# A change to a kernel

A Trainium2 kernel in raw Bass. Each change is traced through the code before it is run; then its result is given, and at the end why.

## The inputs

From the reference program:

~~~python
kernel_name = 'mk_xattn_ffn_d1_seqx_r8_fb1ef3'
~~~

The reference program's inputs, by name, type and shape:

~~~text
x: float32 [16, 128, 128]
ctx_1024: float32 [16, 128, 128]
mask_BxS2_if1: int32 [16, 128]
L0_xattn_Wq: float32 [128, 128]
L0_xattn_Wk: float32 [128, 128]
L0_xattn_Wv: float32 [128, 128]
L0_xattn_Wo: float32 [128, 128]
L0_ffn_wg: float32 [8, 128]
L0_ffn_w1: float32 [8, 256, 128]
L0_ffn_w3: float32 [8, 256, 128]
L0_ffn_w2: float32 [8, 128, 256]
~~~

## The kernel

This version passes the check below. Parts that the changes do not touch are left out, as marked.

~~~python
from contextlib import ExitStack
import numpy as np
import concourse.bass as bass
from concourse import mybir
F32 = mybir.dt.float32
F32R = mybir.dt.float32r
I32 = mybir.dt.int32
ALU = mybir.AluOpType
ACT = mybir.ActivationFunctionType
X = mybir.AxisListType.X
P = 128
B, S, D = 16, 128, 128
H, HD = 16, 8
NG, NJ = 4, 4
R = 32
QB = 4
NQ = B // QB
T = QB * S
E, I = 8, 256
NB = E * I // P
SCALE = float(HD) ** -0.5
NEG = -1.0e9 / SCALE
EPS = 1e-5
SH = 3
CT = 128
ROUTED = 2 * (NQ - 1) * T
FULL_TILES = (ROUTED - E * (CT - 1) + CT - 1) // CT
FIRST_TILES = (ROUTED - E) // CT + E
NT = (2 * B * S - E) // CT + E
NTS = (FULL_TILES, NT - FULL_TILES)
NC = B * S // CT
REG = B * S + CT
RW = D + 1
PAIRS = 2 * B * S
IN_RANGE = "counts are at most the capacity of a region, and the table ends in a minimum with the last row or expert"
XR, GR, YR = 15, 3, 14
def split_constant(v):
    bits = np.float32(v).view(np.uint32)
    hi = np.uint32(bits & np.uint32(0xFFFFF000)).view(np.float32)
    return float(hi), float(np.float32(np.float32(v) - hi))
C_ID, C_CQ, C_CK, C_ONE, C_HEAD, C_BATCH, C_LOW, C_BIAS = 0, 128, 129, 130, 132, 148, 152, 216
C_TRI, C_ALL, C_BASE, C_FULL, C_UPTO, C_IDS, C_STEP, C_TILE = 344, 472, 600, 608, 632, 888, 888 + 2 * B, 904 + 2 * B
C_N = C_TILE + NT
C_PAD, C_END = C_N, C_N + RW
# ... lines 45 to 76 left out
WORK_BANKS, STACK_BANKS = (6, 7), (0, 1, 6, 7)
EARLY_FILLS = {4: [("x2T", 0)], 6: [("lg", 0)], 10: [("rk", 0)], 12: [("x2T", 1)], 14: [("lg", 1)], 18: [("rk", 1)]}
LAST_FILLS = {2: [("x2T", 2)], 4: [("lg", 2)], 7: [("rk", 2)], 8: [("cn", 0)]}
WEIGHT_STEPS = {0: [0, 1], 2: [2, 3], 3: [4], 4: [5], 8: [6], 9: [7], 12: [8], 14: [9], 16: [10], 17: [11]}
END_FILLS = [("x2T", NQ - 1), ("lg", NQ - 1), ("rk", NQ - 1), ("cn", 1)]
def last_fills(tick):
    return LAST_FILLS.get(tick, [])
# ... lines 84 to 108 left out
STACKS = [(0, 0), (1, 0), (1, 1), (1, 2), (1, 3), (0, 1), (0, 2), (0, 3)]
NS = len(STACKS)
def stacks(u):
    return sorted(STACKS, reverse=True, key=lambda s: s[0]) if u == 0 else STACKS
def program(nc, x, ctx_in, mask, Wq, Wk, Wv, Wo, wg, w1, w3, w2, consts, xg, ys, out):
    slot, bank_of, turn, uses = slot_order()
    with ExitStack() as stack:
        def sb(name, shape, dt=F32):
            return stack.enter_context(nc.sbuf_tensor(name, shape, dt))
        def sem(name):
            return stack.enter_context(nc.semaphore(name))
# ... lines 120 to 148 left out
        step = sb("step", [P, 2 * E])
# ... lines 150 to 153 left out
        stats = sb("stats", [P, QB, 6])
        mv = sb("mv", [P, 2 * NQ, QB, 2])
        ve = sb("ve", [P, QB])
        rstd = sb("rstd", [P, 2 * NQ, QB])
        halves = sb("halves", [P, QB])
        x_hi = sb("x_hi", [P, T], F32R)
        x_lo = sb("x_lo", [P, T], F32R)
        ck_hi = sb("ck_hi", [P, T], F32R)
        ck_lo = sb("ck_lo", [P, T], F32R)
        cT = sb("cT", [P, T])
        ck = sb("ck", [P, T])
        st_hi = sb("st_hi", [P, SH, T], F32R)
        st = sb("st", [P, 2, 2, NG, T], F32R)
        bd = sb("bd", [P, 6, NG * NJ * P], F32R)
        m_neg = sb("m_neg", [P, QB * H])
        m_hi = sb("m_hi", [P, QB * H], F32R)
        m_hl = sb("m_hl", [P, 2, QB * H])
        mT = sb("mT", [P, P])
        m_bd = sb("m_bd", [P, H, P], F32R)
        unused = sb("unused", [P, 1])
        big = sb("big", [P, 4, 2048])
        oT = w_nat[:, :, :].rearrange("p (k a) d -> p k (a d)", k=2)
        rz = sb("rz", [P, H])
        on = sb("on", [P, P])
        onT = sb("onT", [P, P])
        lg = sb("lg", [P, QB, E])
        lsum = sb("lsum", [P, QB])
        sel = sb("sel", [P, QB, E])
        dif = sb("dif", [P, QB, E])
        rank = sb("rank", [P, QB, E])
        th = sb("th", [P, QB, E])
        ew = sb("ew", [P, QB, E])
        raw13 = sb("raw13", [P, 2, NB * P])
        prob = [big[:, k, :].rearrange("p (h q) -> p h q", h=H) for k in range(2)]
        va = [big[:, 2 + k, 0:QB * H * R].rearrange("p (m r) -> p m r", r=R) for k in range(2)]
        def bd_slot(k, n):
            return bd[:, 3 * (1 - k) + n % 3, :].rearrange("p (g j q) -> p g j q", g=NG, j=NJ)
        wt = bd[:, :, :].rearrange("p w (k c) -> p w k c", k=NB)
        w3_lo = st[:, 0, 1, :, :].rearrange("p g (m c) -> p (g m) c", c=P)
        wt_hi = [wt[:, 0], wt[:, 2], wt[:, 4]]
        wt_lo = [wt[:, 1], w3_lo, wt[:, 5]]
        raw = [raw13[:, 0, :], raw13[:, 1, :], ctx_all[:, :, :].rearrange("p b d -> p (b d)")]
        def sent_rows(q):
            if q == 2:
                return st_hi[:, :, :].bitcast(F32).rearrange("p s t -> p (s t)")[:, 0:2 * QB * RW].rearrange("p (b k c) -> p b k c", b=QB, k=2)
            return rows2[:, q % 3, :, :, :]
        x2s = [cT, ck]
        def routing_scratch(q):
            gt, eq = (x2s[q % 2][:, k * QB * E * E:(k + 1) * QB * E * E].rearrange("p (b e f) -> p b e f", b=QB, e=E) for k in range(2))
            return gt, eq
        line = m_hl[:, :, :].rearrange("p a m -> p (a m)")
        got = raw13[:, :, :].rearrange("p k (b d) -> p k b d", b=B)
        o_sb = ctx_all
        ctxT = ctx_all[:, :, :].rearrange("p (u b) d -> p u (b d)", u=NQ)
        flat = st[:, :, :, :, :].rearrange("p a b g t -> p (a b g) t")
        g_hi = [flat[:, 8 + k, 0:I] for k in range(GR)]
        g_lo = [flat[:, 11 + k, 0:I] for k in range(GR)]
        t_hi = [flat[:, 14, k * CT:(k + 1) * CT] for k in range(2)]
        t_lo = [flat[:, 15, k * CT:(k + 1) * CT] for k in range(2)]
        space = big[:, :, :].rearrange("p a t -> p (a t)")
        sil = [space[:, k * I:(k + 1) * I] for k in range(2)]
        gg = [space[:, (2 + k) * I:(3 + k) * I] for k in range(2)]
        y_sb = [space[:, 2048 + k * D:2048 + (k + 1) * D] for k in range(YR)]
        acc = [space[:, 4 * I + k * D:4 * I + (k + 1) * D] for k in range(2)]
        xt = [space[:, 4096 + k * RW:4096 + (k + 1) * RW] for k in range(XR)]
        bank = [stack.enter_context(nc.psum_tensor(f"bank{k}", [P, 512], F32)) for k in range(8)]
        def work_bank(name):
            return bank[bank_of[name]]
        s1 = bank[0:4]
        s2 = [bank[2], bank[3]]
        ob = [bank[4], bank[5]]
        def s1_ring(u):
            return 2 if u else 4
        hb = [bank[0], bank[1]]
# ... lines 228 to 263 left out
        kbd_ready = [sem(f"kbd_ready{k}") for k in range(3)]
        qbd_ready = [sem(f"qbd_ready{k}") for k in range(3)]
        s1_full, max_done = sem("s1_full"), sem("max_done")
        mhl_ready = sem("mhl_ready")
        first_half = sem("first_half")
# ... lines 269 to 277 left out
        sil_ready, gg_ready = sem("sil_ready"), sem("gg_ready")
        ghi_ready, glo_ready = sem("ghi_ready"), sem("glo_ready")
        down_done = sem("down_done")
        ysb_ready = sem("ysb_ready")
        def into_sbuf(name):
            return work_taken[bank_of[name]]
        def taken(engine, name):
            engine.wait_ge(into_sbuf(name), turn[name] + 1)
        def stacks_in(engine, u, is_k):
            for k, (kind, _) in enumerate(stacks(u)):
                if kind == is_k:
                    taken(engine, ("st", u, k))
        def diagonal_in(engine, k, n):
            engine.wait_ge((kbd_ready if k else qbd_ready)[n % 3], 16 * NJ * (n // 3 + 1) - (32 if k and n % 3 == 0 else 0))
            if k and n == 0:
                engine.wait_ge(first_half, 32)
        x_d = x.rearrange("(u b) s d -> u s b d", b=QB)
        out_d = out.rearrange("(u b) s d -> u s b d", b=QB)
        mask_d = mask.rearrange("(u b) s -> u (b s)", b=QB)
        def stack_columns(ws):
            heads = ws[:, :, :, :].rearrange("p k g (j r) -> p (k g j) r", j=NJ)
            return heads[:, :, 0:3 * HD].rearrange("p h (t d) -> p h t d", t=3)
        def three_times(w):
            return w.rearrange("p k (h d) -> p (k h) d", d=HD).unsqueeze(2).to_broadcast([P, 2 * H, 3, HD])
        block = stack.enter_context(nc.Block())
        @block.sync
        def _(sp):
            def load(u):
                sp.dma_start(x_all[:, QB * u:QB * (u + 1), :], x_d[u]).then_inc(in_x[u], 16)
                sp.dma_start(ctxT[:, u, :], ctx_in[u]).then_inc(in_ctx[u], 16)
# ... lines 308 to 311 left out
            sp.wait_ge(in_ctx[0], 16)
            for u in range(1, NQ):
                load(u)
            for k, w in enumerate((w1, w3)):
                sp.dma_start(raw[k], w).then_inc(in_w13, 16)
            def block_diagonal(k, n):
                u, b = divmod(n, QB)
                stacks_in(sp, u, k)
                if n >= 3:
                    sp.wait_ge(s1_full if k else s2_full, NG * (n - 2))
                else:
                    sp.wait_ge(bd_cleared, 3 if k else 6)
                for j in range(2 if k and n == 0 else NJ):
                    rows = slice(R * j, R * (j + 1))
                    sp.dma_start(bd_slot(k, n)[rows, :, j, :].bitcast(F32), st[rows, u % 2, k, :, b * S:(b + 1) * S].bitcast(F32)
                                 ).then_inc((kbd_ready if k else qbd_ready)[n % 3], 16)
            for u in range(NQ + 1):
                if u == NQ:
                    sp.wait_ge(work_full, slot["V", NQ - 1] + 1)
                    sp.wait_ge(ck_ready, NQ)
                    sp.dma_start(raw[2], w2).then_inc(in_w2, 16)
                for k, b in ((1, 0), (1, 1), (1, 2), (0, 3), (1, 3)):
                    if k and u < NQ:
                        block_diagonal(1, QB * u + b)
                    if not k and u >= 1:
                        block_diagonal(0, QB * (u - 1) + b)
                if u < NQ:
                    block_diagonal(0, QB * u)
                    block_diagonal(0, QB * u + 1)
                    block_diagonal(0, QB * u + 2)
            def fill_pads():
                sp.wait_ge(pad_ready, 1)
                sp.dma_start(xg[E * REG:E * REG + CT, :], consts[:, C_PAD:C_PAD + RW]).then_inc(padded, 16)
                _, at = nc.values_load_multi_w_load_instructions(pad[0:1, :], [mybir.EngineType.SP], min_val=0, max_val=E * REG - CT,
                                                                 skip_runtime_bounds_check_because=IN_RANGE)
                for row in at:
                    sp.dma_start(xg[bass.ds(row, CT), :], consts[:, C_PAD:C_PAD + RW]).then_inc(padded, 16)
            def open_phase(f):
                if f:
                    fill_pads()
                sp.wait_ge(tab_ready, f + 1)
                _, at = nc.values_load_multi_w_load_instructions(tab[0:1, 0, NTS[0] * f:NTS[0] * f + NTS[f]], [mybir.EngineType.SP],
                                                                 min_val=0, max_val=E * REG, skip_runtime_bounds_check_because=IN_RANGE)
                for q in (range(3) if f == 0 else range(3, NQ)):
                    for k in range(2):
                        sp.wait_ge(sent[q][k], 16 * QB)
                if f:
                    sp.wait_ge(padded, 16 * (E + 1))
                return list(at)
            rows = open_phase(0)
            sp.wait_ge(o_full, 3 * QB)
            for n in range(NT):
                if n == NTS[0]:
                    rows += open_phase(1)
                if n >= XR:
                    sp.wait_ge(t_full, n - XR + 1)
                    sp.wait_ge(ysb_out[(n - XR) % YR], 16 * ((n - XR) // YR + 1))
                sp.dma_start(xt[n % XR], xg[bass.ds(rows[n], CT), :]).then_inc(in_t[n % XR], 16)
            def results_back(count):
                for k in range(YR):
                    sp.wait_ge(ysb_out[k], 16 * ((count - 1 - k) // YR + 1))
# ... lines 373 to 394 left out
        def _(pe):
            def columns(first, last):
                pe.wait_ge(tab_ready, 1 if first < NTS[0] else 2)
                _, at = nc.values_load_multi_w_load_instructions(tab[0:1, 1, first:last], [mybir.EngineType.PE],
                                                                 min_val=0, max_val=(E - 1) * I, skip_runtime_bounds_check_because=IN_RANGE)
                return list(at)
            col = []
            def claim(name):
                if turn[name]:
                    pe.wait_ge(into_sbuf(name), turn[name])
                return work_bank(name)
            def split_product(o, w_parts, m_parts, extra=None):
                pairs = [(w_parts[0], m_parts[0]), (w_parts[0], m_parts[1]), (w_parts[1], m_parts[0])]
                if extra is not None:
                    pairs.append(extra)
                for k, (w, m) in enumerate(pairs):
                    last = nc.tensor.matmul(o, w, m, start=(k == 0), stop=(k == len(pairs) - 1))
                return last
            def transpose4(name, pieces):
                o = claim(name)
                for k, piece in enumerate(pieces):
                    last = nc.tensor.transpose(o[0:piece.shape[1], P * k:P * k + piece.shape[0]], piece,
                                               ident[0:piece.shape[0], 0:piece.shape[0]])
                last.then_inc(work_full, 1)
            pe.wait_ge(in_c, 16)
            def heads_by_query(n):
                pe.wait_ge(oT_ready, n + 1)
                for half in range(2):
                    last = nc.tensor.transpose(ob[n % 2][:, (2 + half) * P:(3 + half) * P], oT[:, n % 2, half * P:(half + 1) * P], ident)
                last.then_inc(oq_full, 1)
            def heads_by_dim(n):
                pe.wait_ge(on_ready, n + 1)
                nc.tensor.transpose(ob[n % 2][:, 0:P], on[:, :], ident).then_inc(on_full, 1)
            def project_out(n):
                pe.wait_ge(onT_ready, n + 1)
                if n == 0:
                    pe.wait_ge(in_wo, 16)
                nc.tensor.matmul(ob[n % 2][:, P:2 * P], onT[:, :], wo_s[:, :], start=True, stop=True).then_inc(y_full, 1)
            def fill(name):
                kind, q = name
# ... lines 435 to 452 left out
                if kind == "cn":
                    o = claim(name)
                    nc.tensor.matmul(o[:, 0:E], cst[:, C_ALL:C_ALL + P], cum[:, QB * 3 if q == 0 else B, :], start=True, stop=True).then_inc(work_full, 1)
            def transpose_tokens(u):
                pe.wait_ge(xn_ready, QB * (u + 1))
                transpose4(("xT", u), [xn[:, b, :] for b in range(QB)])
            def transpose_maxima(u):
                pe.wait_ge(mhl_ready, u + 1)
                transpose4(("MT", u), [m_hl[:, :, :].rearrange("p a m -> p (a m)")])
            def context_values(u):
                o = claim(("V", u))
                pe.wait_ge(in_ctx[u], 16)
                if u == 0:
                    pe.wait_ge(in_wv, 16)
                for b in range(QB):
                    last = nc.tensor.matmul(o[:, b * D:(b + 1) * D], ctxT[:, u, b * S:(b + 1) * S], wvT[:, :], start=True, stop=True)
                last.then_inc(work_full, 1)
# ... lines 470 to 506 left out
            def values(n):
                if n >= 2:
                    pe.wait_ge(x2_done, n - 1)
                if n % QB == 0:
                    taken(pe, ("V", n // QB))
                for half in range(2):
                    pe.wait_ge(prob_ready, NG * n + 2 * half + 2)
                    for i in range(2):
                        for j in range(NJ):
                            last = nc.tensor.matmul(ob[n % 2][R * j:R * (j + 1), half * P:(half + 1) * P],
                                                    va[(n // QB) % 2][:, ((n % QB) * 4 + half * 2 + i) * NJ + j, :],
                                                    prob[n % 2][:, NJ * (2 * half + i) + j, :], start=(i == 0), stop=(i == 1),
                                                    tile_position=(0, R * j))
                last.then_inc(o_full, 1)
            context_values(0)
            transpose_tokens(0)
            for u in range(NQ + 1):
                front(u)
                for b in range(QB + 1):
                    for g in range(NG):
                        if u >= 1 and b < QB:
                            n = QB * (u - 1) + b
                            k = NG * n + g
                            if g == 0:
                                diagonal_in(pe, 0, n)
                            if k >= 2:
                                pe.wait_ge(prob_ready, k - 1)
                            if k == 0:
                                pe.wait_ge(setup_ready, 3)
                            if b == 0:
                                pe.wait_ge(mbd_ready, NG * (u - 1) + g + 1)
                            nc.tensor.matmul(s2[k % 2][:, :], ones_b[:, b, :],
                                             m_bd[:, NJ * g:NJ * (g + 1), :].rearrange("p h q -> p (h q)"),
                                             start=True, stop=False)
                            nc.tensor.matmul(s2[k % 2][:, :], st[:, (u - 1) % 2, 1, g, b * S:(b + 1) * S],
                                             bd_slot(0, n)[:, g, :, :].rearrange("p j q -> p (j q)"),
                                             start=False, stop=True).then_inc(s2_full, 1)
                        if u < NQ and b >= 1:
                            n = QB * u + b - 1
                            k = NG * n + g
                            if g == 0:
                                if b == 1:
                                    stacks_in(pe, u, 0)
                                    stacks_in(pe, u, 1)
                                diagonal_in(pe, 1, n)
                            if k >= s1_ring(u):
                                pe.wait_ge(max_done, k - s1_ring(u) + 1)
                            nc.tensor.matmul(s1[k % s1_ring(u)][:, :], st[:, u % 2, 0, g, (b - 1) * S:b * S],
                                             bd_slot(1, n)[:, g, :, :].rearrange("p j q -> p (j q)"),
                                             start=True, stop=True).then_inc(s1_full, 1)
                        if u >= 1 and b >= 1 and g == 1:
                            values(QB * (u - 1) + b - 1)
                        if u >= 1 and b >= 2 and g < 3:
                            (heads_by_query, heads_by_dim, project_out)[g](QB * (u - 1) + b - 2)
                        if (b, g) == (4, 0) and u + 1 < NQ:
                            transpose_tokens(u + 1)
                        if u + 1 == NQ:
                            for name in EARLY_FILLS.get(NG * b + g, []):
                                fill(name)
                        if u == NQ:
                            for name in last_fills(NG * b + g):
# ... lines 568 to 572 left out
            def turn_tile(n):
                pe.wait_ge(in_t[n % XR], 16 * (n // XR + 1))
                if n >= 2:
                    pe.wait_ge(tlo_ready, n - 1)
                nc.tensor.transpose(tb[n % 2], xt[n % XR][:, 0:D], ident).then_inc(t_full, 1)
            first_high = bd[:, 0:3:2, :]
            first_low = [wt_lo[k].rearrange("p k c -> p (k c)") for k in range(2)]
            second = bd[:, 4:6, :]
            def hidden(n):
                pe.wait_ge(tlo_ready, n + 1)
                if n >= 2:
                    pe.wait_ge(gg_ready, n - 1)
                h = hb[n % 2]
                both = h[:, :].rearrange("p (k i) -> p k i", k=2)
                nc.tensor.matmul(both, t_lo[n % 2], first_high[:, :, bass.ds(col[n], I)], start=True, stop=False)
                nc.tensor.matmul(both, t_hi[n % 2], first_high[:, :, bass.ds(col[n], I)], start=False, stop=False)
                for k in range(2):
                    last = nc.tensor.matmul(h[:, k * I:(k + 1) * I], t_hi[n % 2], first_low[k][:, bass.ds(col[n], I)],
                                            start=False, stop=(k == 1))
                last.then_inc(h_full, 1)
            def turn_hidden(n):
                pe.wait_ge(gg_ready, n + 1)
                if n >= 2:
                    pe.wait_ge(glo_ready, n - 1)
                for c in range(2):
                    last = nc.tensor.transpose(gb[n % 2][:, c * P:(c + 1) * P], gg[n % 2][:, c * P:(c + 1) * P], ident)
                last.then_inc(gT_full, 1)
            def down(n):
                pe.wait_ge(glo_ready, n + 1)
                if n == 0:
                    pe.wait_ge(x2_done, B)
                else:
                    pe.wait_ge(ysb_ready, n)
                o = yb[:, 0:2 * D].rearrange("p (k d) -> p k d", k=2)
                for c in range(2):
                    w = second[:, :, bass.ds(col[n] + c * P, D)]
                    nc.tensor.matmul(o, g_hi[n % GR][:, c * P:(c + 1) * P], w, start=(c == 0), stop=False)
                    last = nc.tensor.matmul(o, g_lo[n % GR][:, c * P:(c + 1) * P], w, start=False, stop=(c == 1))
                last.then_inc(down_done, 1)
# ... lines 612 to 641 left out
        def _(act):
            def copy(o, i):
                return nc.scalar.activation(o, i, ACT.Copy)
            def full(name):
                act.wait_ge(work_full, slot[name] + 1)
# ... lines 647 to 650 left out
            def clear_diagonal(k):
                act.wait_ge(in_c, 16)
                nc.scalar.activation(bd[:, k, :], cst[:, C_ID:C_ID + 1].to_broadcast([P, NG * NJ * P]), ACT.Copy, scale=0.0
                                     ).then_inc(bd_cleared, 1)
# ... lines 655 to 659 left out
            def take_heads(n):
                act.wait_ge(o_full, n + 1)
                if n >= 2:
                    act.wait_ge(oq_full, n - 1)
                copy(oT[:, n % 2, :], ob[n % 2][:, 0:2 * P]).then_inc(oT_ready, 1)
            def take_normalised(n):
                act.wait_ge(on_full, n + 1)
                if n:
                    act.wait_ge(y_full, n)
                copy(onT[:, :], ob[n % 2][:, 0:P]).then_inc(onT_ready, 1)
            def take_weights(k):
                if k == 0:
                    act.wait_ge(in_w13, 32)
                    act.wait_ge(s1_full, NG * B)
                if k == NB // 2:
                    act.wait_ge(in_w2, 16)
                    act.wait_ge(s2_full, NG * (B - 2))
                copy(wt_hi[k // 4][:, 4 * (k % 4):4 * (k % 4) + 4, :].rearrange("p k c -> p (k c)"),
                     raw[k // 4][:, 512 * (k % 4):512 * (k % 4 + 1)]).then_inc(whi_ready, 1)
            def prepare(q):
                full(("x2T", q))
                if q >= 2:
                    act.wait_ge(work_full, slot["lg", q - 2] + 1)
                    act.wait_ge(rows_ready, q - 1)
                copy(x2s[q % 2][:, :], work_bank(("x2T", q))[:, :]).then_inc(into_sbuf(("x2T", q)), 1)
            def squash(q):
                act.wait_ge(dif_ready, q + 1)
                nc.scalar.activation(th[:, :, :], dif[:, :, :], ACT.Tanh, scale=0.5).then_inc(th_ready, 1)
            def next_tokens(u, step):
                if step == 1 and u < NQ:
                    full(("xT", u))
                    copy(x_hi[:, :], work_bank(("xT", u))[:, :]).then_inc(xhi_ready, 1)
                if step == 3 and u < NQ:
                    act.wait_ge(ck_ready, u + 1)
                    copy(ck_hi[:, :], ck[:, :]).then_inc(ckhi_ready, 1)
# ... lines 695 to 697 left out
            for u in range(NQ + 1):
# ... lines 699 to 701 left out
                if u < NQ:
# ... lines 703 to 709 left out
                    for i in range(2):
                        last = copy(dst[:, :, i, :, HD * i:HD * (i + 1)], src[:, :, i, :, :])
                    last.then_inc(into_sbuf(("V", u)), 1)
                    for k, (is_k, g) in enumerate(stacks(u)):
                        if k == 2 and u >= 2:
# ... lines 715 to 729 left out
                for b in range(QB + 1 if u else 0):
                    for g in range(NG):
# ... lines 732 to 748 left out
                        if b < QB:
# ... lines 750 to 754 left out
                            nc.scalar.activation(prob[n % 2][:, NJ * g:NJ * (g + 1), :].rearrange("p h q -> p (h q)"),
                                                 s2[k % 2][:, :], ACT.Exp, scale=SCALE).then_inc(prob_ready, 1)
                        if u == NQ:
                            for k in WEIGHT_STEPS.get(NG * b + g, []):
# ... lines 759 to 767 left out
            def round_tile(n):
                act.wait_ge(t_full, n + 1)
                if n >= 2:
                    act.wait_ge(h_full, n - 1)
                copy(t_hi[n % 2], tb[n % 2]).then_inc(thi_ready, 1)
            def round_hidden(n):
                act.wait_ge(gT_full, n + 1)
                if n >= GR:
                    act.wait_ge(down_done, n - GR + 1)
                copy(g_hi[n % GR], gb[n % 2][:, 0:I]).then_inc(ghi_ready, 1)
# ... lines 778 to 792 left out
        def _(pool):
            steps = [0]
            def own(ins):
                steps[0] += 1
                ins.then_inc(pool_done, 1)
                pool.wait_ge(pool_done, steps[0])
            def load_mask(u):
                if u:
                    pool.wait_ge(mask_ready, u)
                pool.dma_start(mask_i[:, :], mask_d[u].partition_broadcast(P)).then_inc(in_mask[u], 16)
            load_mask(0)
            nc.gpsimd.memset(halves[:, :], -0.5)
            nc.gpsimd.memset(ws_hi[:, :, :, :].bitcast(F32), 0.0)
            nc.gpsimd.memset(ws_lo[:, :, :, :].bitcast(F32), 0.0).then_inc(ws_cleared, 1)
            def inverse_deviation(m):
                pool.wait_ge(var_ready, m + 1)
                own(nc.gpsimd.tensor_scalar(ve[:, :], mv[:, m, :, 1], EPS, None, ALU.add))
                nc.gpsimd.tensor_tensor(rstd[:, m, :], ve[:, :], halves[:, :], ALU.pow).then_inc(rstd_ready, 1)
            inverse_deviation(0)
            def mask_context(u):
                pool.wait_ge(in_ctx[u], 16)
                pool.wait_ge(mask_ready, u + 1)
                if u:
                    pool.wait_ge(cklo_ready, u)
                nc.gpsimd.tensor_tensor(ck[:, :], ctxT[:, u, :], keep[:, u % 2, :], ALU.mult).then_inc(ck_ready, 1)
            def send(n, k):
                if n % QB:
                    pool.wait_ge(sent[n // QB][k], 16 * (n % QB))
                pool.indirect_dma_start(xg, bass.IndirectOffsetOnAxis(rows_i[:, n, k:k + 1], 0), sent_rows(n // QB)[:, n % QB, k, :],
                                        None, bounds_check=E * REG - CT - 1, oob_is_err=False).then_inc(sent[n // QB][k], 16)
            def send_quartet(q):
                pool.wait_ge(rows_ready, q + 1)
                for m in range(2 * QB):
                    send(QB * q + m // 2, m % 2)
            mask_context(0)
            load_mask(1)
            stacks_in(pool, 0, 1)
            pool.wait_ge(bd_cleared, 3)
            for j in range(2, NJ):
                rows = slice(R * j, R * (j + 1))
                pool.dma_start(bd_slot(1, 0)[rows, :, j, :].bitcast(F32), st[rows, 0, 1, :, 0:S].bitcast(F32)).then_inc(first_half, 16)
            for u in range(NQ + 1):
                if u:
                    taken(pool, ("MT", u - 1))
                    if u >= 2:
                        pool.wait_ge(s2_full, NG * QB * (u - 1))
                    for g in range(NG):
                        nc.gpsimd.tensor_tensor(m_bd[:, NJ * g:NJ * (g + 1), :], mT[:, :].unsqueeze(1).to_broadcast([P, NJ, P]),
                                                cst[:, C_HEAD + NJ * g:C_HEAD + NJ * (g + 1)].unsqueeze(2).to_broadcast([P, NJ, P]),
                                                ALU.mult).then_inc(mbd_ready, 1)
                if u + 1 < NQ:
                    inverse_deviation(u + 1)
                    mask_context(u + 1)
                    if u + 2 < NQ:
                        load_mask(u + 2)
                if u + 1 == NQ:
                    inverse_deviation(NQ)
                    inverse_deviation(NQ + 1)
                    send_quartet(0)
            inverse_deviation(NQ + 2)
            send_quartet(1)
            send_quartet(2)
            inverse_deviation(NQ + 3)
            for n in range(NT):
                pool.wait_ge(ysb_ready, n + 1)
                pool.wait_ge(in_t[n % XR], 16 * (n // XR + 1))
                back = 2 if n < NT - 6 else 4
                if n >= back:
                    pool.wait_ge(ysb_out[(n - back) % YR], 16 * ((n - back) // YR + 1))
                pool.indirect_dma_start(ys, bass.IndirectOffsetOnAxis(xt[n % XR][:, D:RW].bitcast(I32), 0), y_sb[n % YR], None,
                                        bounds_check=PAIRS - 1, oob_is_err=False).then_inc(ysb_out[n % YR], 16)
                if n == 1:
                    send_quartet(NQ - 1)
        @block.vector
        def _(dve):
            steps = [0]
            def mark(ins):
                steps[0] += 1
                ins.then_inc(dve_done, 1)
                return steps[0]
            def own(ins):
                dve.wait_ge(dve_done, mark(ins))
            def full(name):
                dve.wait_ge(work_full, slot[name] + 1)
            marked = [0]
            def row_statistics(n0, b):
                marked[0] = mark(nc.vector.bn_stats(stats[:, b, :], x_all[:, n0 + b, :]))
            def mean_variance(m):
                dve.wait_ge(dve_done, marked[0])
                for b in range(QB):
                    ins = nc.vector.bn_aggr(mv[:, m, b, :], stats[:, b, :])
                    if b < QB - 1:
                        mark(ins)
                ins.then_inc(var_ready, 1)
            def statistics(n0, m):
                for b in range(QB):
                    row_statistics(n0, b)
                mean_variance(m)
            def normalise_batch(n0, m, b):
# ... lines 892 to 899 left out
                if m >= NQ:
                    nc.vector.tensor_scalar(sent_rows(m - NQ)[:, b, :, 0:D], x_all[:, n0 + b, :].unsqueeze(1).to_broadcast([P, 2, D]),
                                            mv[:, m, b, 0:1], rstd[:, m, b:b + 1], ALU.subtract, ALU.mult).then_inc(xn_ready, 1)
                    return
                nc.vector.tensor_scalar(xn[:, b, :], x_all[:, n0 + b, :], mv[:, m, b, 0:1], rstd[:, m, b:b + 1],
                                        ALU.subtract, ALU.mult).then_inc(xn_ready, 1)
            def normalise(n0, m):
                for b in range(QB):
                    normalise_batch(n0, m, b)
            def masks(u, step):
                if step == 0:
                    dve.wait_ge(in_mask[u], 16)
                    if u >= 2:
                        dve.wait_ge(work_full, slot["st", u - 2, NS - 1] + 1)
                        dve.wait_ge(ck_ready, u - 1)
                    marked[0] = mark(nc.vector.tensor_scalar(nokeep[:, u % 2, :], mask_i[:, :], 0, None, ALU.is_equal))
                else:
                    dve.wait_ge(dve_done, marked[0])
                    nc.vector.tensor_scalar(keep[:, u % 2, :], nokeep[:, u % 2, :].bitcast(F32), -1.0, 1.0, ALU.mult, ALU.add
                                            ).then_inc(mask_ready, 1)
            def clear_values(k):
                own(nc.vector.memset(va[k][:, :, :], 0.0))
                v = va[k].rearrange("p (m i j) r -> p m i j r", i=2, j=NJ)
                nc.vector.memset(v[:, :, 0, :, 16:17], 1.0)
                nc.vector.memset(v[:, :, 1, :, 17:18], 1.0).then_inc(va_cleared, 1)
# ... lines 925 to 938 left out
            def ones_b_columns():
                nc.vector.tensor_copy(ones_b[:, :, :], cst[:, C_BATCH:C_BATCH + QB].unsqueeze(2).to_broadcast([P, QB, P])
                                      ).then_inc(setup_ready, 1)
            def context_rest(u):
                dve.wait_ge(ckhi_ready, u + 1)
                nc.vector.tensor_tensor(ck_lo[:, :], ck[:, :], ck_hi[:, :].bitcast(F32), ALU.subtract).then_inc(cklo_ready, 1)
            def take_projection(n):
                dve.wait_ge(y_full, n + 1)
                nc.vector.tensor_tensor(x_all[:, n, :], ob[n % 2][:, P:2 * P], x_all[:, n, :], ALU.add).then_inc(x2_done, 1)
            def normalise_heads(n):
                dve.wait_ge(oq_full, n + 1)
                heads = ob[n % 2][:, 2 * P:4 * P].rearrange("p (m r) -> p m r", r=R)
                own(nc.vector.reciprocal(rz[:, :].rearrange("p (m i) -> p m i", i=2), heads[:, :, 16:18]))
                if n:
                    dve.wait_ge(on_full, n)
                nc.vector.tensor_tensor(on[:, :].rearrange("p (m i d) -> p m i d", i=2, d=HD),
                                        heads[:, :, 0:16].rearrange("p m (i d) -> p m i d", i=2),
                                        rz[:, :].rearrange("p (m i) -> p m i", i=2).unsqueeze(3).to_broadcast([P, 8, 2, HD]),
                                        ALU.mult).then_inc(on_ready, 1)
            def round_maxima():
                own(nc.vector.tensor_copy(m_hi[:, :], m_neg[:, :]))
                nc.vector.tensor_copy(m_hl[:, 0, :], m_hi[:, :].bitcast(F32))
                nc.vector.tensor_tensor(m_hl[:, 1, :], m_neg[:, :], m_hi[:, :].bitcast(F32), ALU.subtract).then_inc(mhl_ready, 1)
            def second_statistics(q):
                dve.wait_ge(x2_done, QB * (q + 1))
                statistics(QB * q, NQ + q)
            def routing_step(q, k):
# ... lines 966 to 969 left out
                if k == 0:
                    full(("lg", q))
                    nc.vector.tensor_copy(lg[:, :, :].rearrange("p b e -> p (b e)"),
                                          work_bank(("lg", q))[:, 0:QB * E]).then_inc(into_sbuf(("lg", q)), 1)
                    taken(dve, ("lg", q))
                    own(nc.vector.tensor_tensor(eq, other, this, ALU.is_equal))
# ... lines 976 to 981 left out
                if k == 2:
                    for b in range(QB):
                        ins = nc.vector.tensor_tensor(cum[:, QB * q + b + 1, :], cum[:, QB * q + b, :], sel[:, b, :], ALU.add)
                        dve.wait_ge(dve_done, mark(ins))
                    nc.vector.tensor_tensor(ew[:, :, :], sel[:, :, :], lg[:, :, :], ALU.mult).then_inc(sel_ready, 1)
                    dve.wait_ge(sel_ready, q + 1)
                    own(nc.vector.tensor_reduce(lsum[:, :], ew[:, :, :], X, ALU.add))
# ... lines 989 to 992 left out
            def place_rows(q):
                full(("rk", q))
                ins = nc.vector.tensor_tensor(place[:, :, :], work_bank(("rk", q))[:, 0:QB * E].rearrange("p (b e) -> p b e", e=E),
                                              cst[:, C_BASE:C_BASE + E].unsqueeze(1).to_broadcast([P, QB, E]), ALU.add)
                ins.then_inc(into_sbuf(("rk", q)), 1)
                taken(dve, ("rk", q))
                own(nc.vector.tensor_tensor(spread[:, :, :, :], place[:, :, :].unsqueeze(2).to_broadcast([P, QB, 2, E]), which[:, :, :, :],
                                            ALU.mult))
                own(nc.vector.tensor_reduce(line[:, 0:2 * QB].rearrange("p (b k) -> p b k", k=2), spread[:, :, :, :], X, ALU.add))
                nc.vector.tensor_copy(rows_i[:, QB * q:QB * (q + 1), :].rearrange("p b k -> p (b k)"), line[:, 0:2 * QB]).then_inc(rows_ready, 1)
                dve.wait_ge(rows_ready, q + 1)
            def weigh(q):
                dve.wait_ge(th_ready, q + 1)
                own(nc.vector.tensor_scalar(ew[:, :, :], th[:, :, :], 0.5, 0.5, ALU.mult, ALU.add))
                own(nc.vector.tensor_tensor(spread[:, :, :, :], ew[:, :, :].unsqueeze(2).to_broadcast([P, QB, 2, E]), which[:, :, :, :],
                                            ALU.mult))
                own(nc.vector.tensor_reduce(wgt[:, QB * q:QB * (q + 1), :], spread[:, :, :, :], X, ALU.add))
            upto = cst[:, C_UPTO:C_UPTO + 4 * E * E].rearrange("p (m f) -> p m f", f=2 * E)
            base = cst[:, C_BASE:C_BASE + E]
            def counts(f):
                full(("cn", f))
                nc.vector.tensor_copy(cnt[:, :], work_bank(("cn", f))[:, 0:E]).then_inc(into_sbuf(("cn", f)), 1)
                taken(dve, ("cn", f))
            def tiles_of(out_tiles, first, last, compare):
                c = last - first
                need = x2s[0][:, 0:E * c].rearrange("p (e f) -> p e f", e=E)
                own(nc.vector.tensor_tensor(need, cnt[:, :].unsqueeze(2).to_broadcast([P, E, c]),
                                            cst[:, C_FULL + first:C_FULL + last].unsqueeze(1).to_broadcast([P, E, c]), compare))
                own(nc.vector.tensor_reduce(out_tiles, need, X, ALU.add))
# ... lines 1022 to 1052 left out
            def other_tiles(part):
# ... lines 1054 to 1059 left out
                if part == 0:
                    counts(1)
                    nc.vector.tensor_tensor(pad[:, :], cnt[:, :], base, ALU.add).then_inc(pad_ready, 1)
                    tiles_of(tiles[:, :], 0, NC, ALU.is_gt)
                    own(nc.vector.tensor_tensor(group[:, 1, :], tiles[:, :], begun[:, :], ALU.subtract))
# ... lines 1065 to 1073 left out
                if part == 2:
# ... lines 1075 to 1077 left out
                    own(nc.vector.scalar_tensor_tensor(spot, number, float(CT), spot, ALU.mult, ALU.add))
                    nc.vector.tensor_scalar(tab[:, 0, NTS[0]:NT], spot, origin[:, 0:1], float(E * REG), ALU.add, ALU.min).then_inc(tab_ready, 1)
            def rest_of_weights(k):
                dve.wait_ge(whi_ready, k + 1)
                if k == NB // 2:
                    dve.wait_ge(s2_full, NG * (B - 1))
                piece = slice(4 * (k % 4), 4 * (k % 4) + 4)
                nc.vector.tensor_tensor(wt_lo[k // 4][:, piece, :].rearrange("p k c -> p (k c)"), raw[k // 4][:, 512 * (k % 4):512 * (k % 4 + 1)],
                                        wt_hi[k // 4][:, piece, :].rearrange("p k c -> p (k c)").bitcast(F32),
                                        ALU.subtract).then_inc(wlo_ready, 1)
            def split_tokens(u):
                full(("xT", u))
                dve.wait_ge(xhi_ready, u + 1)
                nc.vector.tensor_tensor(x_lo[:, :], work_bank(("xT", u))[:, :], x_hi[:, :].bitcast(F32),
                                        ALU.subtract).then_inc(into_sbuf(("xT", u)), 1)
            context_rest(0)
            split_tokens(0)
            ones_b_columns()
            for u in range(NQ + 1):
                if u >= 2:
                    normalise_heads(QB * (u - 1) - 1)
                if u >= 1:
                    full(("MT", u - 1))
                    if u >= 2:
                        dve.wait_ge(mbd_ready, NG * (u - 1))
                    nc.vector.tensor_copy(mT[:, :], work_bank(("MT", u - 1))[:, 0:P]).then_inc(into_sbuf(("MT", u - 1)), 1)
                if u == NQ:
                    take_projection(QB * (u - 1) - 1)
                    second_statistics(2)
                    place_rows(1)
                if u < NQ:
# ... lines 1109 to 1111 left out
                        dve.wait_ge(s1_full, NG * QB * (u - 1))
                        dve.wait_ge(s2_full, NG * QB * (u - 1))
                        for n in range(QB * (u - 1) - 3, QB * (u - 1)):
                            diagonal_in(dve, 1, n)
                            diagonal_in(dve, 0, n)
                    for k, (is_k, g) in enumerate(stacks(u)):
                        if k == 4 and u >= 2:
                            take_projection(QB * (u - 1) - 1)
                        n = NS * u + k
                        full(("st", u, k))
                        dve.wait_ge(sthi_ready, n + 1)
                        nc.vector.scalar_tensor_tensor(
                            st[:, u % 2, is_k, g, :], st_hi[:, n % SH, :].bitcast(F32),
                            cst[:, (C_CK if is_k else C_CQ):(C_CK if is_k else C_CQ) + 1],
                            work_bank(("st", u, k))[:, :], ALU.mult, ALU.add).then_inc(into_sbuf(("st", u, k)), 1)
                if u == 0:
                    clear_values(1)
                for b in range(QB + 1):
                    for g in range(NG):
                        if u < NQ:
                            n0, m = QB * (u + 1), u + 1
                            if u + 1 < NQ:
                                if (b, g) == (1, 0):
                                    dve.wait_ge(in_x[u + 1], 16)
                                if b == 1:
                                    row_statistics(n0, g)
                                if (b, g) == (2, 0):
# ... lines 1139 to 1195 left out
            def rest_of_tile(n):
                dve.wait_ge(thi_ready, n + 1)
                nc.vector.tensor_tensor(t_lo[n % 2], tb[n % 2], t_hi[n % 2].bitcast(F32), ALU.subtract).then_inc(tlo_ready, 1)
            def rest_of_hidden(n):
                dve.wait_ge(ghi_ready, n + 1)
                nc.vector.tensor_tensor(g_lo[n % GR], gb[n % 2][:, 0:I], g_hi[n % GR].bitcast(F32), ALU.subtract).then_inc(glo_ready, 1)
            def take_rows(n):
                dve.wait_ge(down_done, n + 1)
                if n >= YR:
                    dve.wait_ge(ysb_out[n % YR], 16 * (n // YR))
                nc.vector.tensor_reduce(y_sb[n % YR], yb[:, 0:2 * D].rearrange("p (k d) -> p d k", k=2), X, ALU.add).then_inc(ysb_ready, 1)
            def gather(b):
                if b >= QB * (NQ - 1):
                    if b % 2 == 0:
                        dve.wait_ge(in_last[b % QB // 2], 32)
                elif b % QB == 0:
                    dve.wait_ge(in_g[b // QB], 32)
                own(nc.vector.scalar_tensor_tensor(acc[b % 2], got[:, 0, b, :], wgt[:, b, 0:1], x_all[:, b, :], ALU.mult, ALU.add))
                ins = nc.vector.scalar_tensor_tensor(o_sb[:, b, :], got[:, 1, b, :], wgt[:, b, 1:2], acc[b % 2], ALU.mult, ALU.add)
                if b % QB == QB - 1 or b == QB * (NQ - 1) + 1:
                    ins.then_inc(o_ready, 1)
# ... lines 1217 to 1220 left out
            for n in range(NT + 3):
# ... lines 1222 to 1225 left out
                if n < NT:
                    dve.wait_ge(sil_ready, n + 1)
                    if n >= 2:
                        dve.wait_ge(gT_full, n - 1)
                    nc.vector.tensor_tensor(gg[n % 2], sil[n % 2], hb[n % 2][:, I:2 * I], ALU.mult).then_inc(gg_ready, 1)
                if n == NT + 2:
                    gather(1)
# ... lines 1233 to 1249 left out
_INS = ["x", "ctx_1024", "mask_BxS2_if1", "L0_xattn_Wq", "L0_xattn_Wk", "L0_xattn_Wv", "L0_xattn_Wo", "L0_ffn_wg",
        "L0_ffn_w1", "L0_ffn_w3", "L0_ffn_w2"]
def kernel(**inputs):
# ... lines 1253 to 1265 left out
    args = [nc.dram_tensor(name, a.shape, mybir.dt.from_np(a.dtype), kind="ExternalInput").ap() for name, a in arrays.items()]
    out = nc.dram_tensor("out", (B, S, D), F32, kind="ExternalOutput").ap()
    xg = nc.dram_tensor("xg", (E * REG + CT, RW), F32, kind="Internal").ap()
    ys = nc.dram_tensor("ys", (PAIRS, D), F32, kind="Internal").ap()
# ... lines 1270 to 1272 left out
~~~

## The check

Each version is built for the chip and then run in the instruction-level simulator with its race detector on. The run must end, and the outputs must be finite and agree with the reference within bounds. A version can fail by a data race, a semaphore race, a deadlock, NaN or inf, wrong values, a read of memory that it has not written, or a refusal by the build. The simulator fills memory that was never written with NaN and refuses most reads of bytes that still belong to an earlier tile.

## Change 1, to the kernel above

~~~diff
--- before.py
+++ after.py
@@ -163,7 +163,7 @@
         cT = sb("cT", [P, T])
         ck = sb("ck", [P, T])
         st_hi = sb("st_hi", [P, SH, T], F32R)
-        st = sb("st", [P, 2, 2, NG, T], F32R)
+        st = sb("st", [P, 2, 2, QB, NG, P], F32R)
         bd = sb("bd", [P, 6, NG * NJ * P], F32R)
         m_neg = sb("m_neg", [P, QB * H])
         m_hi = sb("m_hi", [P, QB * H], F32R)
@@ -187,9 +187,9 @@
         prob = [big[:, k, :].rearrange("p (h q) -> p h q", h=H) for k in range(2)]
         va = [big[:, 2 + k, 0:QB * H * R].rearrange("p (m r) -> p m r", r=R) for k in range(2)]
         def bd_slot(k, n):
-            return bd[:, 3 * (1 - k) + n % 3, :].rearrange("p (g j q) -> p g j q", g=NG, j=NJ)
+            return bd[:, 3 * (1 - k) + n % 3, :].rearrange("p (j g q) -> p g j q", g=NG, j=NJ)
         wt = bd[:, :, :].rearrange("p w (k c) -> p w k c", k=NB)
-        w3_lo = st[:, 0, 1, :, :].rearrange("p g (m c) -> p (g m) c", c=P)
+        w3_lo = st[:, 0, 1, :, :, :].rearrange("p b g c -> p (b g) c")
         wt_hi = [wt[:, 0], wt[:, 2], wt[:, 4]]
         wt_lo = [wt[:, 1], w3_lo, wt[:, 5]]
         raw = [raw13[:, 0, :], raw13[:, 1, :], ctx_all[:, :, :].rearrange("p b d -> p (b d)")]
@@ -205,7 +205,7 @@
         got = raw13[:, :, :].rearrange("p k (b d) -> p k b d", b=B)
         o_sb = ctx_all
         ctxT = ctx_all[:, :, :].rearrange("p (u b) d -> p u (b d)", u=NQ)
-        flat = st[:, :, :, :, :].rearrange("p a b g t -> p (a b g) t")
+        flat = st[:, :, :, :, :, :].rearrange("p a k b g c -> p (a k b) (g c)")
         g_hi = [flat[:, 8 + k, 0:I] for k in range(GR)]
         g_lo = [flat[:, 11 + k, 0:I] for k in range(GR)]
         t_hi = [flat[:, 14, k * CT:(k + 1) * CT] for k in range(2)]
@@ -287,8 +287,12 @@
             for k, (kind, _) in enumerate(stacks(u)):
                 if kind == is_k:
                     taken(engine, ("st", u, k))
+        def blocks(whole, shift):
+            pitch = whole.ap[0][0]
+            return bass.AP(whole.tensor, whole.offset, [[R * pitch + shift, NJ], [pitch, R], [1, NG * P]])
         def diagonal_in(engine, k, n):
-            engine.wait_ge((kbd_ready if k else qbd_ready)[n % 3], 16 * NJ * (n // 3 + 1) - (32 if k and n % 3 == 0 else 0))
+            first = k and n % 3 == 0
+            engine.wait_ge((kbd_ready if k else qbd_ready)[n % 3], 16 * (n // 3 + 1) + (16 if first else 0))
             if k and n == 0:
                 engine.wait_ge(first_half, 32)
         x_d = x.rearrange("(u b) s d -> u s b d", b=QB)
@@ -321,10 +325,14 @@
                     sp.wait_ge(s1_full if k else s2_full, NG * (n - 2))
                 else:
                     sp.wait_ge(bd_cleared, 3 if k else 6)
-                for j in range(2 if k and n == 0 else NJ):
-                    rows = slice(R * j, R * (j + 1))
-                    sp.dma_start(bd_slot(k, n)[rows, :, j, :].bitcast(F32), st[rows, u % 2, k, :, b * S:(b + 1) * S].bitcast(F32)
-                                 ).then_inc((kbd_ready if k else qbd_ready)[n % 3], 16)
+                if k and n == 0:
+                    for j in range(2):
+                        rows = slice(R * j, R * (j + 1))
+                        sp.dma_start(bd_slot(k, n)[rows, :, j, :].bitcast(F32), st[rows, u % 2, k, b, :, :].bitcast(F32)
+                                     ).then_inc((kbd_ready if k else qbd_ready)[n % 3], 16)
+                    return
+                sp.dma_start(blocks(bd_slot(k, n)[:, :, :, :].bitcast(F32), NG * P), blocks(st[:, u % 2, k, b, :, :].bitcast(F32), 0)
+                             ).then_inc((kbd_ready if k else qbd_ready)[n % 3], 16)
             for u in range(NQ + 1):
                 if u == NQ:
                     sp.wait_ge(work_full, slot["V", NQ - 1] + 1)
@@ -538,8 +546,8 @@
                             nc.tensor.matmul(s2[k % 2][:, :], ones_b[:, b, :],
                                              m_bd[:, NJ * g:NJ * (g + 1), :].rearrange("p h q -> p (h q)"),
                                              start=True, stop=False)
-                            nc.tensor.matmul(s2[k % 2][:, :], st[:, (u - 1) % 2, 1, g, b * S:(b + 1) * S],
-                                             bd_slot(0, n)[:, g, :, :].rearrange("p j q -> p (j q)"),
+                            nc.tensor.matmul(s2[k % 2][:, :].rearrange("p (j q) -> p j q", j=NJ), st[:, (u - 1) % 2, 1, b, g, :],
+                                             bd_slot(0, n)[:, g, :, :],
                                              start=False, stop=True).then_inc(s2_full, 1)
                         if u < NQ and b >= 1:
                             n = QB * u + b - 1
@@ -551,8 +559,8 @@
                                 diagonal_in(pe, 1, n)
                             if k >= s1_ring(u):
                                 pe.wait_ge(max_done, k - s1_ring(u) + 1)
-                            nc.tensor.matmul(s1[k % s1_ring(u)][:, :], st[:, u % 2, 0, g, (b - 1) * S:b * S],
-                                             bd_slot(1, n)[:, g, :, :].rearrange("p j q -> p (j q)"),
+                            nc.tensor.matmul(s1[k % s1_ring(u)][:, :].rearrange("p (j q) -> p j q", j=NJ), st[:, u % 2, 0, b - 1, g, :],
+                                             bd_slot(1, n)[:, g, :, :],
                                              start=True, stop=True).then_inc(s1_full, 1)
                         if u >= 1 and b >= 1 and g == 1:
                             values(QB * (u - 1) + b - 1)
@@ -830,7 +838,7 @@
             pool.wait_ge(bd_cleared, 3)
             for j in range(2, NJ):
                 rows = slice(R * j, R * (j + 1))
-                pool.dma_start(bd_slot(1, 0)[rows, :, j, :].bitcast(F32), st[rows, 0, 1, :, 0:S].bitcast(F32)).then_inc(first_half, 16)
+                pool.dma_start(bd_slot(1, 0)[rows, :, j, :].bitcast(F32), st[rows, 0, 1, 0, :, :].bitcast(F32)).then_inc(first_half, 16)
             for u in range(NQ + 1):
                 if u:
                     taken(pool, ("MT", u - 1))
@@ -1121,9 +1129,9 @@
                         full(("st", u, k))
                         dve.wait_ge(sthi_ready, n + 1)
                         nc.vector.scalar_tensor_tensor(
-                            st[:, u % 2, is_k, g, :], st_hi[:, n % SH, :].bitcast(F32),
+                            st[:, u % 2, is_k, :, g, :], st_hi[:, n % SH, :].rearrange("p (b c) -> p b c", b=QB).bitcast(F32),
                             cst[:, (C_CK if is_k else C_CQ):(C_CK if is_k else C_CQ) + 1],
-                            work_bank(("st", u, k))[:, :], ALU.mult, ALU.add).then_inc(into_sbuf(("st", u, k)), 1)
+                            work_bank(("st", u, k))[:, :].rearrange("p (b c) -> p b c", b=QB), ALU.mult, ALU.add).then_inc(into_sbuf(("st", u, k)), 1)
                 if u == 0:
                     clear_values(1)
                 for b in range(QB + 1):
~~~

### Trace

1. The hunks, in order.
 - `st` becomes `[P, 2, 2, QB, NG, P]`: batch outside group, same size.
 - `bd_slot` is now laid out `(j g q)`; `w3_lo` and `flat` are rewritten for the new `st`.
 - `blocks` is new and hand-builds a three-dimension access pattern. `diagonal_in` has new counts on `kbd_ready` and `qbd_ready`.
 - `block_diagonal` issues one DMA in place of four, except for k=1, n=0.
 - Two matmuls, into `s2` and `s1`, take new views.
 - The pool DMA for n=0 takes a new `st` slice.
 - The VectorE write of `st` becomes a `[P, 4, 128]` strided view.

2. Sizes and aliases. The old `st` row was 2·2·4·512 = 8192 elements, and the new one is 2·2·4·4·128 = 8192, so space does not change. `w3_lo` is `st[:, 0, 1]`, elements 2048 to 4095, seen as 16 pieces of 128, which are the old bytes. `flat` gives 16 rows of 512 with row index a·8 + k·4 + b. Rows 8 to 15 are again the a=1 half, so `g_hi`, `g_lo`, `t_hi` and `t_lo` keep their bytes. `wt` views `bd` without regard to the slot layout. Nothing moves here.

3. VectorE write. For each stack the output is `st[:, u % 2, is_k, :, g, :]`: four runs of 128 at a step of 512. The inputs `st_hi[:, n % SH, :]` and the work bank are split as (b c), 4 by 128. Shapes agree, and there is one SBUF and one PSUM tensor input, so the PSUM limit for this engine is kept. Stacks g=0..3 together fill all 16 blocks of each `is_k` half. `stacks_in` waits for all four stacks of a kind, so no unwritten block is read by a correctly addressed copy.

4. Matmul operands. The stationary operand `st[:, u % 2, 0, b - 1, g, :]` is 128 contiguous columns, and the same tokens as the old `(b - 1) * S:b * S` of group g. The moving operand `bd_slot(1, n)[:, g, :, :]` has NJ=4 runs of 128 at a step of 512, 512 columns in all. The output is one 2 KiB bank seen as (j q), dense. Later readers of `s1` and `s2` see the same column order. Dimension 0 of each operand is the plain partition step, so these operands are legal.

5. Are the semaphore counts right?
 - k=1, n=0: two sync DMAs raise `kbd_ready[0]` to 32; the wait is 16·1 + 16 = 32, with `first_half` at 32 for the pool pair.
 - k=1, n=3: one more gives 48; the wait is 16·2 + 16 = 48.
 - k=1, n=1: 16 against 16. n=15: the sixth on slot 0 gives 32 + 5·16 = 112; the wait is 16·6 + 16 = 112.
 - k=0, n=15: six DMAs give 96; the wait is 16·6 = 96.
 
 Each increment has its match, so a deadlock does not come from here.

6. Can two DMAs in flight share one count? The DMA for n=3 is issued after `s1_full` reaches NG·1 = 4. TensorE reaches that only after `diagonal_in(pe, 1, 0)` has seen the full count. At n=15 the wait is NG·13 = 52, so n=12 is finished. The same holds for `s2_full` on the k=0 side. At u ≥ 2 VectorE waits on `diagonal_in` for the last three n before it overwrites `st`, and the totals of step 5 still mean landed data. This suspicion closes.

7. The n=0 copies. Destination `bd_slot(1, 0)[rows, :, j, :]` covers partitions 32j to 32j+31 and elements 512j to 512j+511, now contiguous. Source `st[rows, 0, 1, 0, :, :]` is 512 contiguous elements, g outside c. Both sides take partitions from dimension 0. The sync pair and the pool pair write disjoint rows.

8. Now `blocks`, first used at k=1, n=1. The destination pitch is 6·2048 = 12288 elements. The pattern is `[[32*12288 + 512, 4], [12288, 32], [1, 512]]`. Read flatly, index (j, r, e) is partition 32j + r, column 512j + e of the slot, which is exactly the wanted diagonal. The source is `[[32*8192, 4], [8192, 32], [1, 512]]`, flatly partition 32j + r, columns 0 to 511. In flat reading the values are right, and the zeroes off the diagonal survive.

9. Does the machine read it flatly? The second dimension steps one whole row, and it is not the leading one. The Trainium skill's DMA page says that an SBUF-side pattern whose non-leading dimension steps whole partitions builds and runs but mis-addresses: the partition comes from dimension 0 alone, and later steps stay inside that partition's row. Its exemption is for a destination walked through a shape register, and this is a static pattern.

10. Follow that for n=1. Dimension 0 can reach only four starting partitions, about 0, 32, 64 and 96. The r step of 12288 elements is 48 KiB along one partition; r=1 lands 48 KiB past the slot in other tensors, and r=5 is 240 KiB past, beyond the 224 KiB of a partition. On the source side a step is 32 KiB, and r=7 is 224 KiB past. So partitions such as 1 or 33 of the slot keep the zeroes from `bd_cleared`. TensorE then forms scores from mostly zero diagonals, and foreign tensors are overwritten. The dimension-0 step on the destination, 32 rows plus 512 elements, is also no whole number of partitions.

11. Could another letter come first? An implementation that bounds each row would stop at the out-of-row access, and a builder check of the skewed partition step would refuse. The SBUF page says of hand-built patterns that the verifier bounds the whole pattern against the tensor; the last destination element, partition 127 and column 2047 of the slot, is inside `bd`. That leaves wrong data as the documented effect.

12. Weighing. Counts, aliases, operand views and lifetimes all close. The one fault is the partition step in the second dimension of `blocks`, met at the first bulk diagonal copy and repeated for every later n. The forecast is wrong values. The main uncertainty is a simulator that walks the pattern flatly, in which case step 8 shows the result to be right; a refusal or an out-of-bounds stop is also possible.

Verdict before the run: it gives wrong values (chance of passing: 42 in 100).

### Result

The version was refused by the build.

~~~text
ValueError: This dma_start's SBUF side shifts by 512 element(s) at each of the 4 steps of dimension 0. Over 64 or 128 partitions from partition 0 or 64 that is not supported. Issue one dma_start for each step of dimension 0. Refused (out, then in_) for APs bd and st with shapes [4, 32, 512] and [4, 32, 512]; aps [[393728, 4], [12288, 32], [1, 512]] and [[262144, 4], [8192, 32], [1, 512]]
  line 1278, in kernel: program(nc, *args, xg, ys, out)
  line 307, in program: @block.sync
  line 343, in _: block_diagonal(1, QB * u + b)
  line 334, in block_diagonal: sp.dma_start(blocks(bd_slot(k, n)[:, :, :, :].bitcast(F32), NG * P), blocks(st[:, u % 2, k, b, :, :].bitcast(F32), 0)
~~~

## Why change 1 failed

Another version passed the same check. Against the failing version (the hunks that bear on the fault; 7 others are left out):

~~~diff
--- before.py
+++ after.py
@@ -187,9 +187,9 @@
         prob = [big[:, k, :].rearrange("p (h q) -> p h q", h=H) for k in range(2)]
         va = [big[:, 2 + k, 0:QB * H * R].rearrange("p (m r) -> p m r", r=R) for k in range(2)]
         def bd_slot(k, n):
-            return bd[:, 3 * (1 - k) + n % 3, :].rearrange("p (j g q) -> p g j q", g=NG, j=NJ)
+            return bd[:, 3 * (1 - k) + n % 3, :].rearrange("p (g j q) -> p g j q", g=NG, j=NJ)
         wt = bd[:, :, :].rearrange("p w (k c) -> p w k c", k=NB)
-        w3_lo = st[:, 0, 1, :, :, :].rearrange("p b g c -> p (b g) c")
+        w3_lo = st[:, 0, 1, :, :].rearrange("p g (m c) -> p (g m) c", c=P)
         wt_hi = [wt[:, 0], wt[:, 2], wt[:, 4]]
         wt_lo = [wt[:, 1], w3_lo, wt[:, 5]]
         raw = [raw13[:, 0, :], raw13[:, 1, :], ctx_all[:, :, :].rearrange("p b d -> p (b d)")]
@@ -287,12 +287,8 @@
             for k, (kind, _) in enumerate(stacks(u)):
                 if kind == is_k:
                     taken(engine, ("st", u, k))
-        def blocks(whole, shift):
-            pitch = whole.ap[0][0]
-            return bass.AP(whole.tensor, whole.offset, [[R * pitch + shift, NJ], [pitch, R], [1, NG * P]])
         def diagonal_in(engine, k, n):
-            first = k and n % 3 == 0
-            engine.wait_ge((kbd_ready if k else qbd_ready)[n % 3], 16 * (n // 3 + 1) + (16 if first else 0))
+            engine.wait_ge((kbd_ready if k else qbd_ready)[n % 3], 16 * NJ * (n // 3 + 1) - (32 if k and n % 3 == 0 else 0))
             if k and n == 0:
                 engine.wait_ge(first_half, 32)
         x_d = x.rearrange("(u b) s d -> u s b d", b=QB)
@@ -325,14 +321,10 @@
                     sp.wait_ge(s1_full if k else s2_full, NG * (n - 2))
                 else:
                     sp.wait_ge(bd_cleared, 3 if k else 6)
-                if k and n == 0:
-                    for j in range(2):
-                        rows = slice(R * j, R * (j + 1))
-                        sp.dma_start(bd_slot(k, n)[rows, :, j, :].bitcast(F32), st[rows, u % 2, k, b, :, :].bitcast(F32)
-                                     ).then_inc((kbd_ready if k else qbd_ready)[n % 3], 16)
-                    return
-                sp.dma_start(blocks(bd_slot(k, n)[:, :, :, :].bitcast(F32), NG * P), blocks(st[:, u % 2, k, b, :, :].bitcast(F32), 0)
-                             ).then_inc((kbd_ready if k else qbd_ready)[n % 3], 16)
+                for j in range(2 if k and n == 0 else NJ):
+                    rows = slice(R * j, R * (j + 1))
+                    sp.dma_start(bd_slot(k, n)[rows, :, j, :].bitcast(F32), st[rows, u % 2, k, :, b * S:(b + 1) * S].bitcast(F32)
+                                 ).then_inc((kbd_ready if k else qbd_ready)[n % 3], 16)
             for u in range(NQ + 1):
                 if u == NQ:
                     sp.wait_ge(work_full, slot["V", NQ - 1] + 1)
~~~

The message blames the `dma_start` in `block_diagonal` that uses `blocks(bd_slot(k, n)[:, :, :, :].bitcast(F32), NG * P)`. `blocks` forms dimension 0 as `[R * pitch + shift, NJ]`. For `bd` the pitch is 12288 and the shift is 4·128 = 512, so the step is 32·12288 + 512 = 393728, the value printed. The source has shift 0: 32·8192 = 262144, a whole number of rows.

Each of the four steps of dimension 0 thus moves the destination 32 partitions and also 512 elements along the row, and 4·32 makes 128 partitions. The deciding rule, that such a shift over 64 or 128 partitions from partition 0 or 64 is not supported, comes from the message alone. For k=1, n=0 the function returns after its two separate DMAs, so in code order the refused call is k=1, n=1.

The DMA page does not state this rule. It says that a non-leading dimension stepping whole partitions builds and mis-addresses; the message objects instead to the shift in dimension 0.

The repair deletes `blocks` and issues one DMA for each j with `bd_slot(k, n)[rows, :, j, :]`, where dimension 0 steps one row and j is fixed. `diagonal_in` returns to `16 * NJ` counts. That is what the message asks for, and it cures the fault by removing the refused pattern.

On a chip. The build refuses this version, so no program exists and nothing reaches a chip.

The trace in hindsight. Step 11 made the wrong choice. Step 10 had noted that "The dimension-0 step on the destination, 32 rows plus 512 elements, is also no whole number of partitions", and step 11 had named "a builder check of the skewed partition step". It then dropped the refusal because the verifier "bounds the whole pattern against the tensor". That sentence of the SBUF page concerns compute operands and later steps; the same passage says that dimension 0 must step exactly one row and that anything else is refused. It gave no licence for a skewed dimension 0.

Step 9 let the DMA page's rule on later dimensions decide, so steps 9 and 10 followed dimension 1 while the message objects to dimension 0. Step 12 then called the partition step in the second dimension the one fault, which the message does not mention. The wrong-data consequences in step 10 are not run. The printed `[[R * pitch + shift, NJ]` with `NG * P` passed as the shift already showed 393728 against 393216.

The counts in steps 5 and 6 hold on a recount: 112 for k=1, n=15 and 96 for k=0, n=15. No second fault was named.

To carry over. When several per-block DMAs are merged through a hand-built SBUF access pattern, check that each step of dimension 0 is a whole number of rows; a diagonal shift hidden in that step can be refused by the build even where its flat arithmetic is right and inside the tensor.
